# First version of a diagonal (row) LSTM with group norm and residual, raw engine programs with hand-placed semaphores and two image chains

A Trainium2 kernel in raw Bass, reviewed for correctness before it was run.

## The reference

~~~python
import numpy as np
import jax
import jax.numpy as jnp
def _softmax(x, axis=-1):
    return jax.nn.softmax(x, axis=axis)
def _gelu(x):
    return jax.nn.gelu(x, approximate=True)
def _silu(x):
    return jax.nn.silu(x)
def _sigmoid(x):
    return jax.nn.sigmoid(x)
def _layernorm(x, axis=-1, eps=1e-5):
    m = jnp.mean(x, axis=axis, keepdims=True)
    v = jnp.var(x, axis=axis, keepdims=True)
    return (x - m) / jnp.sqrt(v + eps)
def _scatter_add(tgt, idx, src, axis=0):
    return tgt.at[idx].add(src)
def _segment_sum(src, seg, n):
    return jax.ops.segment_sum(src, seg, n)
kernel_name = 'mk_conv_preact_d1_conv_nchw128_6e3da5'
def setup_inputs(seed: int = 0):
    np.random.seed(seed)
    _w = jnp.asarray
    def _rec_inputs():
        import jax
        import jax.numpy as jnp
        _gk = jax.random.key(seed)
        x = 7.22e-05 + 1 * jax.random.normal(jax.random.fold_in(_gk, 1), (16, 128, 64, 64), jnp.float32)
        return x
    x = _rec_inputs()
    def _L0_conv_setup():
        import jax, jax.numpy as jnp
        import numpy as np
        from jax import lax
        HIDDEN = 128
        def skew(x):
            B, C, H, W = x.shape
            Ws = W + H - 1
            rows = jnp.arange(H)[:, None]
            cols = jnp.arange(Ws)[None, :]
            src = cols - rows
            valid = (src >= 0) & (src < W)
            idx = jnp.clip(src, 0, W - 1)[None, None]
            g = jnp.take_along_axis(x, jnp.broadcast_to(idx, (B, C, H, Ws)), axis=3)
            return jnp.where(valid[None, None], g, jnp.zeros((), x.dtype))
        def unskew(y, W):
            B, C, H, Ws = y.shape
            idx = (jnp.arange(W)[None, :] + jnp.arange(H)[:, None])[None, None]
            return jnp.take_along_axis(y, jnp.broadcast_to(idx, (B, C, H, W)), axis=3)
        key = jax.random.key(seed)
        k1, k2, k3 = jax.random.split(key, 3)
        C = HIDDEN
        x = jax.random.normal(k1, (16, C, 64, 64), dtype=jnp.float32)
        w_is = jax.random.normal(k2, (4 * C, C), dtype=jnp.float32) * (1.0 / np.sqrt(C))
        b_is = jnp.zeros((4 * C,), dtype=jnp.float32)
        w_ss = jax.random.normal(k3, (4 * C, C, 2), dtype=jnp.float32) * (1.0 / np.sqrt(2 * C))
        b_ss = jnp.zeros((4 * C,), dtype=jnp.float32)
        return {'x': x, 'w_is': w_is, 'b_is': b_is, 'w_ss': w_ss, 'b_ss': b_ss}
    _L0_conv_all = _L0_conv_setup()
    _L0_conv_in = {k: v for k, v in _L0_conv_all.items() if k in ('w_is', 'b_is', 'w_ss', 'b_ss', )}
    del _L0_conv_all
    return {
        "x": x,
        "L0_conv_w_is": _L0_conv_in["w_is"],
        "L0_conv_b_is": _L0_conv_in["b_is"],
        "L0_conv_w_ss": _L0_conv_in["w_ss"],
        "L0_conv_b_ss": _L0_conv_in["b_ss"],
    }
def reference(x, L0_conv_w_is, L0_conv_b_is, L0_conv_w_ss, L0_conv_b_ss):
    import jax
    import jax.numpy as jnp
    def _L0_conv_ref(x, w_is, b_is, w_ss, b_ss):
        import jax, jax.numpy as jnp
        import numpy as np
        from jax import lax
        HIDDEN = 128
        def skew(x):
            B, C, H, W = x.shape
            Ws = W + H - 1
            rows = jnp.arange(H)[:, None]
            cols = jnp.arange(Ws)[None, :]
            src = cols - rows
            valid = (src >= 0) & (src < W)
            idx = jnp.clip(src, 0, W - 1)[None, None]
            g = jnp.take_along_axis(x, jnp.broadcast_to(idx, (B, C, H, Ws)), axis=3)
            return jnp.where(valid[None, None], g, jnp.zeros((), x.dtype))
        def unskew(y, W):
            B, C, H, Ws = y.shape
            idx = (jnp.arange(W)[None, :] + jnp.arange(H)[:, None])[None, None]
            return jnp.take_along_axis(y, jnp.broadcast_to(idx, (B, C, H, W)), axis=3)
        B, C, H, W = x.shape
        xs = skew(x)
        i_s = jnp.einsum('oi,bihw->bohw', w_is, xs) + b_is[None, :, None, None]
        def step(carry, ist):
            h, c = carry
            h_shift = jnp.pad(h, ((0, 0), (0, 0), (1, 0)))[:, :, :-1]
            s_s = jnp.einsum('oi,bih->boh', w_ss[:, :, 0], h_shift) + jnp.einsum('oi,bih->boh', w_ss[:, :, 1], h) + b_ss[None, :, None]
            gates = ist + s_s
            ofi = jax.nn.sigmoid(gates[:, :3 * C])
            o, f, ig = (ofi[:, :C], ofi[:, C:2 * C], ofi[:, 2 * C:])
            g = jnp.tanh(gates[:, 3 * C:])
            c_new = f * c + ig * g
            h_new = o * jnp.tanh(c_new)
            return ((h_new, c_new), h_new)
        h0 = jnp.zeros((B, C, H), dtype=x.dtype)
        c0 = jnp.zeros((B, C, H), dtype=x.dtype)
        i_s_t = jnp.moveaxis(i_s, 3, 0)
        _, hs = lax.scan(step, (h0, c0), i_s_t)
        out = jnp.moveaxis(hs, 0, 3)
        return unskew(out, W)
    def _gn(v, G=32, eps=1e-5):
        B_, C_, H_, W_ = v.shape
        g = v.reshape(B_, G, C_ // G, H_, W_)
        m = jnp.mean(g, axis=(2, 3, 4), keepdims=True)
        s = jnp.var(g, axis=(2, 3, 4), keepdims=True)
        return ((g - m) / jnp.sqrt(s + eps)).reshape(v.shape)
    def _ln_c(v, eps=1e-6):
        m = jnp.mean(v, axis=1, keepdims=True)
        s = jnp.var(v, axis=1, keepdims=True)
        return (v - m) / jnp.sqrt(s + eps)
    def _ln_t(v, eps=1e-5):
        m = jnp.mean(v, axis=-1, keepdims=True)
        s = jnp.var(v, axis=-1, keepdims=True)
        return (v - m) / jnp.sqrt(s + eps)
    def _to_tokens(v):
        B_, C_, H_, W_ = v.shape
        return v.reshape(B_, C_, H_ * W_).transpose(0, 2, 1)
    def _from_tokens(t, like):
        B_, C_, H_, W_ = like.shape
        return t.transpose(0, 2, 1).reshape(B_, C_, H_, W_)
    x = x + _L0_conv_ref(_gn(x), L0_conv_w_is, L0_conv_b_is, L0_conv_w_ss, L0_conv_b_ss)
    return x
_drawn_inputs = setup_inputs
def setup_inputs(seed=0):
    import zlib
    import numpy as np
    out = dict(_drawn_inputs(seed))
    spreads = {'L0_conv_b_is': (0.0, 0.1), 'L0_conv_b_ss': (0.0, 0.1)}
    factors = {}
    for name, (base, spread) in spreads.items():
        noise = np.random.default_rng([zlib.crc32(name.encode()), seed]).standard_normal(out[name].shape)
        drawn = base * np.exp(spread * noise) if base else spread * noise
        out[name] = jnp.asarray(drawn.astype(out[name].dtype))
    for name, factor in factors.items():
        out[name] = (out[name] * factor).astype(out[name].dtype)
    return out
~~~

## The kernel

A first version; none has passed the check yet.

The kernel group-normalises x, runs the skewed LSTM over 127 diagonals in blocks of four steps, and adds x to the hidden state. Sixteen images form two chains of eight, so that one chain's engine work can overlap the other's. Weights, inputs and hidden state are each split into two fp16 parts; every weight row is scaled by a power of two that the activation's `scale` undoes. Only the rows a block needs are computed. Rows that have not yet reached their first pixel share one state, which is copied into newly added rows.

~~~python
from contextlib import ExitStack
import concourse.bass as bass
from concourse import mybir
P = 128
C = 128
H = W = 64
NB = 16
CH = 2
B = NB // CH
G = 4
Q = 4
STEPS = H + W - 1
GROUP = 4
GN_EPS = 1e-5
SUB = 512
XBUF = 3
HBUF = 2
F32 = mybir.dt.float32
F16 = mybir.dt.float16
I32 = mybir.dt.int32
ALU = mybir.AluOpType
ACT = mybir.ActivationFunctionType
AX_X = mybir.AxisListType.X
def plan_blocks():
    blocks = []
    t = 0
    while t < STEPS:
        if t < H:
            lo, hi = 0, min(t + Q, H - 1)
        else:
            lo, hi = t - (W - 1), H - 1
        blocks.append((t, min(Q, STEPS - t), lo, hi - lo + 1))
        t += Q
    return blocks
BLOCKS = plan_blocks()
NBLK = len(BLOCKS)
OFFSET = [0]
for _t, _n, _lo, _rows in BLOCKS:
    OFFSET.append(OFFSET[-1] + _n * B * _rows)
TOTAL = OFFSET[-1]
MAXBLK = Q * B * H
def diagonal_lstm_program(nc, x, x_diag, w_all, b_is, b_ss, ident16, group_mean, out_diag):
    with ExitStack() as ctx:
        def sb(name, shape, dt):
            return ctx.enter_context(nc.sbuf_tensor(name, shape, dt))
        def sem(name):
            return ctx.enter_context(nc.semaphore(name))
        banks = [[ctx.enter_context(nc.psum_tensor(f"gate_{c}_{g}", [P, 512], F32)) for g in range(G)]
                 for c in range(CH)]
        w_nat = sb("w_nat", [P, G, 3, C], F32)
        w_scaled = sb("w_scaled", [P, G, 3 * C], F32)
        w_split = sb("w_split", [P, 2, G, 3, C], F16)
        w_t = sb("w_t", [P, 2, G, 3, C], F16)
        ident = sb("ident", [P, P], F16)
        gmean = sb("gmean", [P, P], F32)
        bias_in = sb("bias_in", [P, 2, G], F32)
        bias = sb("bias", [P, G], F32)
        row_max = sb("row_max", [P, G], F32)
        row_exp = sb("row_exp", [P, G], I32)
        up = sb("up", [P, G], F32)
        down = sb("down", [P, G], F32)
        stage = sb("stage", [P, 2, H * W], F32)
        stats = sb("stats", [P, H * W // SUB, 6], F32)
        moments = sb("moments", [P, CH, B, 2], F32)
        dev = sb("dev", [P, CH, 6, B], F32)
        mean = sb("mean", [P, CH, B], F32)
        rstd = sb("rstd", [P, CH, B], F32)
        x_raw = sb("x_raw", [P, CH, XBUF, MAXBLK], F32)
        x_norm = sb("x_norm", [P, CH, MAXBLK], F32)
        x_hi = sb("x_hi", [P, CH, HBUF, MAXBLK], F16)
        x_lo = sb("x_lo", [P, CH, HBUF, MAXBLK], F16)
        h_hi = sb("h_hi", [P, CH, B, H + 1], F16)
        h_lo = sb("h_lo", [P, CH, B, H + 1], F16)
        cell = sb("cell", [P, CH, B, H], F32)
        h_out = sb("h_out", [P, CH, MAXBLK], F32)
        act_f = sb("act_f", [P, CH, B * H], F32)
        act_i = sb("act_i", [P, CH, B * H], F32)
        act_g = sb("act_g", [P, CH, B * H], F32)
        act_o = sb("act_o", [P, CH, B * H], F32)
        tanh_c = sb("tanh_c", [P, CH, B * H], F32)
        s_consts = sem("consts_loaded")
        s_weights = sem("weights_loaded")
        s_stage = [sem(f"stage_loaded_{j}") for j in range(2)]
        s_stage_read = sem("stage_read")
        s_setup = sem("vector_setup_done")
        s_wsplit = sem("weights_split")
        s_wtrans = sem("weights_transposed")
        s_wready = sem("weights_ready")
        s_gm_in = sem("moments_ready")
        s_gm_out = sem("group_moments_ready")
        s_var = sem("variance_ready")
        s_std = sem("std_ready")
        s_init = sem("state_zeroed")
        s_x = [[sem(f"x_loaded_{c}_{j}") for j in range(XBUF)] for c in range(CH)]
        s_store = [[sem(f"out_stored_{c}_{j}") for j in range(XBUF)] for c in range(CH)]
        s_norm_ts = sem("x_scaled")
        s_norm = [sem(f"x_normalised_{c}") for c in range(CH)]
        s_xhi = [sem(f"x_hi_ready_{c}") for c in range(CH)]
        s_xlo = [sem(f"x_lo_ready_{c}") for c in range(CH)]
        s_pre = [[sem(f"gate_sum_{g}_{c}") for g in "figo"] for c in range(CH)]
        s_act = [[sem(f"gate_{g}_{c}") for g in "figo"] for c in range(CH)]
        s_fc = [sem(f"fc_ig_{c}") for c in range(CH)]
        s_c = [sem(f"cell_ready_{c}") for c in range(CH)]
        s_tc = [sem(f"tanh_cell_{c}") for c in range(CH)]
        s_h = [sem(f"h_ready_{c}") for c in range(CH)]
        s_hhi = [sem(f"h_hi_ready_{c}") for c in range(CH)]
        s_hlo = [sem(f"h_lo_ready_{c}") for c in range(CH)]
        s_new = [sem(f"new_rows_set_{c}") for c in range(CH)]
        s_out = [sem(f"out_added_{c}") for c in range(CH)]
        def block_ap(buf, k):
            _, n, _, rows = BLOCKS[k]
            return buf[:, 0:n * B * rows].rearrange("p (s b r) -> p s b r", s=n, b=B)
        def step_cols(buf, rows, i):
            n = B * rows
            return buf[:, bass.ds(i * n, n)]
        block = ctx.enter_context(nc.Block())
        @block.sync
        def _(sp):
            sp.dma_start(w_nat[:], w_all).then_inc(s_weights, 16)
            sp.dma_start(bias_in[:, 0, :], b_is).then_inc(s_weights, 16)
            sp.dma_start(bias_in[:, 1, :], b_ss).then_inc(s_weights, 16)
            sp.dma_start(ident[:], ident16).then_inc(s_consts, 16)
            sp.dma_start(gmean[:], group_mean).then_inc(s_consts, 16)
            for m in range(NB):
                if m >= 2:
                    sp.wait_ge(s_stage_read, m - 1)
                sp.dma_start(stage[:, m % 2, :], x[m]).then_inc(s_stage[m % 2], 16)
            def load(c, k):
                n = OFFSET[k + 1] - OFFSET[k]
                j = k % XBUF
                if k >= XBUF:
                    sp.wait_ge(s_store[c][j], 16 * (k // XBUF))
                sp.dma_start(x_raw[:, c, j, 0:n], x_diag[c, :, OFFSET[k]:OFFSET[k + 1]]).then_inc(s_x[c][j], 16)
            def store(c, k):
                t0, n, _, _ = BLOCKS[k]
                sp.wait_ge(s_out[c], t0 + n)
                size = OFFSET[k + 1] - OFFSET[k]
                sp.dma_start(out_diag[c, :, OFFSET[k]:OFFSET[k + 1]],
                             x_raw[:, c, k % XBUF, 0:size]).then_inc(s_store[c][k % XBUF], 16)
            for k in range(XBUF - 1):
                for c in range(CH):
                    load(c, k)
            for k in range(NBLK):
                if k + XBUF - 1 < NBLK:
                    if k == 0:
                        for c in range(CH):
                            load(c, XBUF - 1)
                    else:
                        for c in range(CH):
                            store(c, k - 1)
                        for c in range(CH):
                            load(c, k + XBUF - 1)
                elif k > 0:
                    for c in range(CH):
                        store(c, k - 1)
            for c in range(CH):
                store(c, NBLK - 1)
            for c in range(CH):
                for j in range(XBUF):
                    sp.wait_ge(s_store[c][j], 16 * len(range(j, NBLK, XBUF)))
        @block.vector
        def _(dve):
            done = [0]
            def link(ins):
                done[0] += 1
                ins.then_inc(s_setup, 1)
                dve.wait_ge(s_setup, done[0])
            nc.vector.memset(h_hi[:], 0.0)
            nc.vector.memset(h_lo[:], 0.0)
            nc.vector.memset(cell[:], 0.0).then_inc(s_init, 1)
            dve.wait_ge(s_weights, 48)
            nc.vector.tensor_tensor(bias[:], bias_in[:, 0, :], bias_in[:, 1, :], ALU.add)
            link(nc.vector.tensor_reduce(row_max[:], w_nat[:].rearrange("p g s i -> p g (s i)"), AX_X, ALU.max,
                                         apply_absolute_value=True))
            link(nc.vector.tensor_scalar(row_max[:], row_max[:], 2.0 ** -110, None, ALU.max))
            link(nc.vector.tensor_scalar(row_exp[:], row_max[:].bitcast(I32), 0x7F800000, None, ALU.bitwise_and))
            link(nc.vector.tensor_scalar(up[:].bitcast(I32), row_exp[:], -1.0, float(267 << 23), ALU.mult, ALU.add))
            link(nc.vector.tensor_scalar(down[:].bitcast(I32), row_exp[:], float(13 << 23), None, ALU.subtract))
            for g in range(G):
                nc.vector.tensor_scalar(w_scaled[:, g, :], w_nat[:, g].rearrange("p s i -> p (s i)"),
                                        up[:, g:g + 1], None, ALU.mult)
                last = nc.vector.tensor_scalar(w_split[:, 0, g].rearrange("p s i -> p (s i)"),
                                               w_nat[:, g].rearrange("p s i -> p (s i)"),
                                               up[:, g:g + 1], None, ALU.mult)
            link(last)
            last = nc.vector.tensor_tensor(w_split[:, 1].rearrange("p g s i -> p (g s i)"),
                                           w_scaled[:].rearrange("p g n -> p (g n)"),
                                           w_split[:, 0].rearrange("p g s i -> p (g s i)"), ALU.subtract)
            last.then_inc(s_wsplit, 1)
            wt = w_t[:].rearrange("p l g s i -> p (l g s i)")
            dve.wait_ge(s_wtrans, 1)
            for n in range(3):
                last = nc.vector.tensor_copy(wt[:, 1024 * n:1024 * n + 1024], banks[0][n][:].bitcast(F16))
            last.then_inc(s_wready, 1)
            def image_stats(m):
                c, b = divmod(m, B)
                dve.wait_ge(s_stage[m % 2], 16 * (m // 2 + 1))
                for n in range(H * W // SUB):
                    last = nc.vector.bn_stats(stats[:, n, :], stage[:, m % 2, n * SUB:(n + 1) * SUB])
                last.then_inc(s_stage_read, 1)
                dve.wait_ge(s_stage_read, m + 1)
                link(nc.vector.bn_aggr(moments[:, c, b, :], stats[:].rearrange("p n k -> p (n k)")))
            def group_stats(c):
                d = dev[:, c]
                link(nc.vector.tensor_copy(d[:, 0, :], moments[:, c, :, 0]))
                nc.vector.tensor_copy(d[:, 1, :], moments[:, c, :, 1]).then_inc(s_gm_in, 1)
                dve.wait_ge(s_gm_out, 2 * c + 1)
                link(nc.vector.tensor_copy(mean[:, c, :], banks[c][3][:, 0:B]))
                link(nc.vector.tensor_tensor(d[:, 2, :], d[:, 0, :], mean[:, c, :], ALU.subtract))
                link(nc.vector.tensor_tensor(d[:, 2, :], d[:, 2, :], d[:, 2, :], ALU.mult))
                dve.wait_ge(s_gm_in, 2 * c + 1)
                nc.vector.tensor_tensor(d[:, 1, :], d[:, 1, :], d[:, 2, :], ALU.add).then_inc(s_gm_in, 1)
                dve.wait_ge(s_gm_out, 2 * c + 2)
                nc.vector.tensor_scalar(d[:, 3, :], banks[c][3][:, 16:16 + B], GN_EPS, None,
                                        ALU.add).then_inc(s_var, 1)
                dve.wait_ge(s_std, c + 1)
                link(nc.vector.reciprocal(d[:, 5, :], d[:, 4, :]))
                link(nc.vector.tensor_tensor(d[:, 4, :], d[:, 5, :], d[:, 5, :], ALU.mult))
                link(nc.vector.tensor_tensor(d[:, 4, :], d[:, 4, :], d[:, 3, :], ALU.mult))
                link(nc.vector.tensor_scalar(d[:, 4, :], d[:, 4, :], -0.5, 1.5, ALU.mult, ALU.add))
                link(nc.vector.tensor_tensor(rstd[:, c, :], d[:, 5, :], d[:, 4, :], ALU.mult))
            n_ts = [0]
            def normalise(c, k):
                t0, n, lo, rows = BLOCKS[k]
                dve.wait_ge(s_x[c][k % XBUF], 16 * (k // XBUF + 1))
                if k > 0:
                    n_prev = BLOCKS[k - 1][0] + BLOCKS[k - 1][1]
                    dve.wait_ge(s_xhi[c], n_prev)
                    dve.wait_ge(s_xlo[c], n_prev)
                src = block_ap(x_raw[:, c, k % XBUF], k)
                dst = block_ap(x_norm[:, c], k)
                for b in range(B):
                    last = nc.vector.tensor_scalar(dst[:, :, b, :], src[:, :, b, :], mean[:, c, b:b + 1],
                                                   rstd[:, c, b:b + 1], ALU.subtract, ALU.mult)
                left = [(s, t0 + s + 1) for s in range(n) if t0 < H and t0 + s + 1 < lo + rows]
                if left:
                    n_ts[0] += 1
                    last.then_inc(s_norm_ts, 1)
                    dve.wait_ge(s_norm_ts, n_ts[0])
                    for s, r in left:
                        last = nc.vector.memset(dst[:, s, :, r - lo:rows], 0.0)
                last.then_inc(s_norm[c], 1)
            def new_rows(c, k):
                if k == 0 or BLOCKS[k - 1][2] + BLOCKS[k - 1][3] >= H:
                    return
                t0, _, _, rows = BLOCKS[k]
                old = BLOCKS[k - 1][3]
                more = rows - old
                dve.wait_ge(s_hlo[c], t0)
                for buf, first in ((h_hi[:, c], 1), (h_lo[:, c], 1), (cell[:, c], 0)):
                    state = buf[:, :, first + old - 1:first + old]
                    last = nc.vector.tensor_copy(buf[:, :, first + old:first + rows],
                                                 state.to_broadcast([P, B, more]))
                last.then_inc(s_new[c], 1)
            def cell_update(c, k, i):
                t0, n, lo, rows = BLOCKS[k]
                cols = B * rows
                v = lambda buf: buf[:, c, 0:cols].rearrange("p (b r) -> p b r", b=B)
                cc = cell[:, c, :, lo:lo + rows]
                dve.wait_ge(s_act[c][0], i + t0 + 1)
                nc.vector.tensor_tensor(v(act_f), v(act_f), cc, ALU.mult)
                dve.wait_ge(s_act[c][2], i + t0 + 1)
                nc.vector.tensor_tensor(act_g[:, c, 0:cols], act_g[:, c, 0:cols], act_i[:, c, 0:cols],
                                        ALU.mult).then_inc(s_fc[c], 1)
                dve.wait_ge(s_fc[c], i + t0 + 1)
                nc.vector.tensor_tensor(cc, v(act_f), v(act_g), ALU.add).then_inc(s_c[c], 1)
            def hidden(c, k, i):
                t0, n, lo, rows = BLOCKS[k]
                cols = B * rows
                h_view = step_cols(h_out[:, c], rows, i)
                hv = h_view.rearrange("p (b r) -> p b r", b=B)
                if k > 0:
                    dve.wait_ge(s_out[c], t0)
                dve.wait_ge(s_tc[c], i + t0 + 1)
                nc.vector.tensor_tensor(h_view, act_o[:, c, 0:cols], tanh_c[:, c, 0:cols],
                                        ALU.mult).then_inc(s_h[c], 1)
                dve.wait_ge(s_h[c], i + t0 + 1)
                hi = h_hi[:, c, :, lo + 1:lo + 1 + rows]
                nc.vector.tensor_copy(hi, hv).then_inc(s_hhi[c], 1)
                dve.wait_ge(s_hhi[c], i + t0 + 1)
                nc.vector.tensor_tensor(h_lo[:, c, :, lo + 1:lo + 1 + rows], hv, hi,
                                        ALU.subtract).then_inc(s_hlo[c], 1)
            for m in range(NB):
                image_stats(m)
                if m % B == B - 1:
                    group_stats(m // B)
            for c in range(CH):
                normalise(c, 0)
            for k in range(NBLK):
                for c in range(CH):
                    new_rows(c, k)
                if k + 1 < NBLK:
                    for c in range(CH):
                        normalise(c, k + 1)
                with dve.Fori(0, BLOCKS[k][1]) as i:
                    for c in range(CH):
                        cell_update(c, k, i)
                        hidden(c, k, i)
        @block.scalar
        def _(act):
            for c in range(CH):
                act.wait_ge(s_var, c + 1)
                nc.scalar.activation(dev[:, c, 4, :], dev[:, c, 3, :], ACT.Sqrt).then_inc(s_std, 1)
            def split_high(c, k, i):
                _, _, _, rows = BLOCKS[k]
                nc.scalar.copy(step_cols(x_hi[:, c, k % HBUF], rows, i),
                               step_cols(x_norm[:, c], rows, i)).then_inc(s_xhi[c], 1)
            def gates(c, k, i):
                t0, n, lo, rows = BLOCKS[k]
                cols = B * rows
                for g, (buf, func) in enumerate(((act_f, ACT.Sigmoid), (act_i, ACT.Sigmoid),
                                                 (act_g, ACT.Tanh), (act_o, ACT.Sigmoid))):
                    act.wait_ge(s_pre[c][g], i + t0 + 1)
                    nc.scalar.activation(buf[:, c, 0:cols], banks[c][g][:, 0:cols], func, bias=bias[:, g:g + 1],
                                         scale=down[:, g:g + 1]).then_inc(s_act[c][g], 1)
            def tanh_cell(c, k, i):
                t0, n, lo, rows = BLOCKS[k]
                act.wait_ge(s_c[c], i + t0 + 1)
                nc.scalar.activation(tanh_c[:, c, 0:B * rows].rearrange("p (b r) -> p b r", b=B),
                                     cell[:, c, :, lo:lo + rows], ACT.Tanh).then_inc(s_tc[c], 1)
            for c in range(CH):
                act.wait_ge(s_norm[c], 1)
                for i in range(BLOCKS[0][1]):
                    split_high(c, 0, i)
            for k in range(NBLK):
                nxt = k + 1 < NBLK
                if nxt:
                    for c in range(CH):
                        act.wait_ge(s_norm[c], k + 2)
                        if k > 0:
                            act.wait_ge(s_pre[c][3], BLOCKS[k][0])
                steps = BLOCKS[k][1]
                ahead = BLOCKS[k + 1][1] if nxt else 0
                with act.Fori(0, steps) as i:
                    for c in range(CH):
                        gates(c, k, i)
                        tanh_cell(c, k, i)
                        if ahead == steps:
                            split_high(c, k + 1, i)
                if nxt and ahead != steps:
                    for c in range(CH):
                        for i in range(ahead):
                            split_high(c, k + 1, i)
        @block.gpsimd
        def _(pool):
            def split_low(c, k, i, n_hi):
                _, _, _, rows = BLOCKS[k]
                pool.wait_ge(s_xhi[c], n_hi)
                nc.gpsimd.tensor_tensor(step_cols(x_lo[:, c, k % HBUF], rows, i), step_cols(x_norm[:, c], rows, i),
                                        step_cols(x_hi[:, c, k % HBUF], rows, i), ALU.subtract).then_inc(s_xlo[c], 1)
            def add_x(c, k, i):
                t0, _, _, rows = BLOCKS[k]
                pool.wait_ge(s_h[c], i + t0 + 1)
                here = step_cols(x_raw[:, c, k % XBUF], rows, i)
                nc.gpsimd.tensor_tensor(here, here, step_cols(h_out[:, c], rows, i), ALU.add).then_inc(s_out[c], 1)
            for c in range(CH):
                for i in range(BLOCKS[0][1]):
                    split_low(c, 0, i, i + 1)
            for k in range(NBLK):
                nxt = k + 1 < NBLK
                steps = BLOCKS[k][1]
                ahead = BLOCKS[k + 1][1] if nxt else 0
                if nxt:
                    for c in range(CH):
                        pool.wait_ge(s_norm[c], k + 2)
                with pool.Fori(0, steps) as i:
                    for c in range(CH):
                        add_x(c, k, i)
                        if ahead == steps:
                            split_low(c, k + 1, i, i + BLOCKS[k + 1][0] + 1)
                if nxt and ahead != steps:
                    for c in range(CH):
                        for i in range(ahead):
                            split_low(c, k + 1, i, i + BLOCKS[k + 1][0] + 1)
        @block.tensor
        def _(pe):
            pe.wait_ge(s_consts, 32)
            pe.wait_ge(s_wsplit, 1)
            n = 0
            for l in range(2):
                for g in range(G):
                    for s in range(3):
                        dst = banks[0][n // 8][:].bitcast(F16)[:, (n % 8) * C:(n % 8 + 1) * C]
                        last = nc.tensor.transpose(dst, w_split[:, l, g, s, :], ident[:])
                        n += 1
            last.then_inc(s_wtrans, 1)
            for c in range(CH):
                for v, col in ((0, 0), (1, 16)):
                    pe.wait_ge(s_gm_in, 2 * c + v + 1)
                    nc.tensor.matmul(banks[c][3][:, col:col + B], gmean[:], dev[:, c, v, :],
                                     start=True, stop=True).then_inc(s_gm_out, 1)
            pe.wait_ge(s_wready, 1)
            pe.wait_ge(s_var, CH)
            pe.wait_ge(s_init, 1)
            IS, SHIFT, OWN = 0, 1, 2
            def input_products(c, k, i):
                t0, n, lo, rows = BLOCKS[k]
                cols = B * rows
                hi = step_cols(x_hi[:, c, k % HBUF], rows, i)
                low = step_cols(x_lo[:, c, k % HBUF], rows, i)
                for g in range(G):
                    dst = banks[c][g][:, 0:cols]
                    nc.tensor.matmul(dst, w_t[:, 0, g, IS, :], hi, start=True, stop=False)
                    nc.tensor.matmul(dst, w_t[:, 1, g, IS, :], hi, start=False, stop=False)
                    nc.tensor.matmul(dst, w_t[:, 0, g, IS, :], low, start=False, stop=False)
            def state_products(c, k):
                t0, n, lo, rows = BLOCKS[k]
                cols = B * rows
                views = {}
                for part, first in ((SHIFT, lo), (OWN, lo + 1)):
                    views[part] = (h_hi[:, c, :, first:first + rows], h_lo[:, c, :, first:first + rows])
                for g in range(G):
                    dst = banks[c][g][:, 0:cols].rearrange("p (b r) -> p b r", b=B)
                    for part in (SHIFT, OWN):
                        hi, low = views[part]
                        nc.tensor.matmul(dst, w_t[:, 0, g, part, :], hi, start=False, stop=False)
                        nc.tensor.matmul(dst, w_t[:, 1, g, part, :], hi, start=False, stop=False)
                        last = nc.tensor.matmul(dst, w_t[:, 0, g, part, :], low, start=False, stop=part == OWN)
                    last.then_inc(s_pre[c][g], 1)
            made = [0] * CH
            for k in range(NBLK):
                t0, n, lo, rows = BLOCKS[k]
                for c in range(CH):
                    pe.wait_ge(s_xlo[c], t0 + n)
                    if k > 0 and BLOCKS[k - 1][2] + BLOCKS[k - 1][3] < H:
                        made[c] += 1
                        pe.wait_ge(s_new[c], made[c])
                if k == 0:
                    first, start = 1, 1
                    for c in range(CH):
                        input_products(c, k, 0)
                        state_products(c, k)
                else:
                    first = 0
                with pe.Fori(first, n) as i:
                    for c in range(CH):
                        pe.wait_ge(s_act[c][3], i + t0)
                        input_products(c, k, i)
                        pe.wait_ge(s_hlo[c], i + t0)
                        state_products(c, k)
def _diagonal_index():
    import numpy as np
    image, row, col = [], [], []
    for t0, n, lo, rows in BLOCKS:
        t, b, r = np.meshgrid(np.arange(t0, t0 + n), np.arange(B), np.arange(lo, lo + rows), indexing="ij")
        image.append(b.ravel())
        row.append(r.ravel())
        col.append((t - r).ravel())
    image, row, col = (np.concatenate(a) for a in (image, row, col))
    return image, row, col, (col >= 0) & (col < W)
def kernel(x, L0_conv_w_is, L0_conv_b_is, L0_conv_w_ss, L0_conv_b_ss):
    import numpy as np
    import concourse.bacc as bacc
    from concourse.bass_utils import run_bass_kernel_spmd
    x = np.asarray(x)
    w_is, b_is, w_ss, b_ss = (np.asarray(a) for a in (L0_conv_w_is, L0_conv_b_is, L0_conv_w_ss, L0_conv_b_ss))
    order = [1, 2, 3, 0]
    parts = np.stack([w_is, w_ss[:, :, 0], w_ss[:, :, 1]], axis=1)
    w_all = parts.reshape(G, C, 3, C)[order].transpose(1, 0, 2, 3)
    image, row, col, pixel = _diagonal_index()
    chains = x.reshape(CH, B, C, H, W)
    x_diag = np.zeros((CH, C, TOTAL), x.dtype)
    for c in range(CH):
        x_diag[c][:, pixel] = chains[c][image[pixel], :, row[pixel], col[pixel]].T
    arrays = {
        "x": np.ascontiguousarray(x.reshape(NB, C, H * W)),
        "x_diag": x_diag,
        "w_all": np.ascontiguousarray(w_all),
        "b_is": np.ascontiguousarray(b_is.reshape(G, C)[order].T),
        "b_ss": np.ascontiguousarray(b_ss.reshape(G, C)[order].T),
        "ident16": np.eye(P, dtype=np.float16),
        "group_mean": np.kron(np.eye(C // GROUP), np.full((GROUP, GROUP), 1.0 / GROUP)).astype(np.float32),
    }
    nc = bacc.Bacc("TRN2", target_bir_lowering=False, num_devices=1)
    args = [nc.dram_tensor(f"in_{n}", a.shape, mybir.dt.from_np(a.dtype), kind="ExternalInput").ap()
            for n, a in arrays.items()]
    args.append(nc.dram_tensor("out_diag", (CH, C, TOTAL), F32, kind="ExternalOutput").ap())
    diagonal_lstm_program(nc, *args)
    result = run_bass_kernel_spmd(nc, [{f"in_{n}": a for n, a in arrays.items()}], core_ids=[0])
    got = result.results[0]["out_diag"]
    out = np.empty((CH, B, C, H, W), got.dtype)
    for c in range(CH):
        out[c][image[pixel], :, row[pixel], col[pixel]] = got[c][:, pixel].T
    return out.reshape(NB, C, H, W)
~~~

## The check

The check is the build for the chip, then a run in the instruction-level simulator with its race detector on. The run must end, and the outputs must be finite and agree with the reference within bounds. The ways it can end:

A. it passes
B. a data race: two accesses to the same memory (SBUF, PSUM or DRAM) that nothing orders, a PSUM bank conflict among them
C. a semaphore race: a wait that different increments can meet, or an increment or clear that is not ordered with a wait and can change what the wait sees
D. deadlock or hang: instructions wait on each other for ever, whether the build finds the cycle, the simulator stops, or the run times out
E. NaN or inf turns up in an output or on the way
F. wrong values: finite, but they differ from the reference by more than the check allows
G. a read of memory that was never written or still holds another tile's data, or an access out of bounds
H. the build refuses the kernel: no space, an operand or instruction that the hardware rules do not allow, or a check of the builder such as low-precision accumulation
I. the chip stops the program with an error

## The review, before the run

**Space.** The SBUF tensors sum to about 202,600 bytes per partition. The largest are `x_raw` 49,152, `stage` 32,768, and `x_norm`, `x_hi`, `x_lo`, `h_out` at 16,384 each. The Trainium skill's SBUF page gives about 208 KiB (212,992 bytes) usable, so this fits. PSUM uses exactly eight 2 KiB banks. The listing declares 65 semaphores against the 256 on the core, of which some are reserved.

**PSUM banks.** The transposes fill `banks[0][0..2]` with 8 × 128 fp16 each, and DVE copies them out before `s_wready`. The group matmuls use only `banks[c][3]`. The second one, at column 16, waits for `s_gm_in` = 2c+2, which follows the linked copy of `mean`. The main loop starts after `s_wready`, `s_var >= 2` and `s_init`.

At step t, `pe.wait_ge(s_act[c][3], i + t0)` means all four gates of step t−1 have been read. One `start=True` opens each bank's group, and the eight later matmuls cover the same columns (at most 8·64 = 512). ScalarE reads bank g only after `s_pre[c][g]`.

**Hidden state.** PE waits `s_hlo[c] >= t` before its state products. DVE overwrites `h_hi` only after `s_tc >= t+1`. ScalarE issues that tanh after all four `s_pre` waits, so PE has finished reading.

`act_f`, `act_i`, `act_g`, `act_o` and `tanh_c` are rewritten only after a chain through `s_hlo` and PE. The same-engine read-after-write pairs on DVE are closed by `link`, `s_stage_read`, `s_fc`, `s_h`, `s_hhi`, `s_hlo` or a round trip through another engine; `s_norm_ts` orders the memset in `normalise` after the writes it overwrites.

**Input buffers.**
- `x_norm` is single. `normalise(c, k+1)` waits for `s_xhi` and `s_xlo` at t0+n of block k, so both readers are done.
- `x_hi` has two slots. ScalarE waits `s_pre[c][3] >= BLOCKS[k][0]` before writing block k+1 over block k−1. GpSimd's `x_lo` write follows `s_xhi`, so it inherits that order.
- `x_raw` has three slots. `load(c, k)` waits for 16·(k//3) stores. For k = 31 that is 160, from blocks 1, 4, …, 28, and store 28 is issued just before.
- `h_out` is reused only after `s_out[c] >= t0`.
- `stage` reuse waits for `s_stage_read >= m-1`, which counts image m−2.

**Progress.** DVE at block k needs the splits of block k, which ScalarE and GpSimd make during block k−1 from data normalised before that loop. Block 0's splits stand outside the loops. The 4-to-3 step change at block 31 takes the `ahead != steps` path, giving `s_xlo` = 127, which PE awaits. PE runs step 0 statically and `Fori(1, n)` continues with waits of 1 and up. No cycle was found. `s_weights` (48) and `s_consts` (32) are awaited only at full totals, and each other semaphore's increments come in one order.

**Geometry.** Block t0 < 64 holds rows 0..min(t0+4, 63). Its last old row, t0, is still before its first pixel at time t0−1, so `new_rows` copies the right state. That state is uniform over rows and images, because x is zeroed there and the row above is also before its first pixel. In the second half, rows past column 63 feed only other such columns. `h` index 0 stays zero for the row-0 shift. PE counts `s_new` under the same condition as DVE.

**Gate order and weights.** `order = [1, 2, 3, 0]` gives f, i, g, o and matches the activations. Index 1 is the shifted tap and index 2 the row's own tap, as in the reference.

**Numerics.** `up` = 2^(140−e) and `down` = 2^(e−140), so scaled rows stay below 2^14, inside fp16. The clamp at 2^-110 keeps both exponents legal, and the integer steps are multiples of 2^23, exact in fp32. Group variance adds the squared mean difference, and the Newton step for `rstd` is right. Only the low·low products are dropped.

**Uninitialised reads.** State is memset, each block loads exactly the columns it uses, and the padding in `x_diag` is zero.

**Least trust.** The build surface deserves the least: register-valued waits and slices inside per-engine `Fori`, the integer immediate to `bitwise_and`, the flattened `bn_aggr` input, and `to_broadcast`. After that comes the reliance on in-order completion, such as `act_i` being covered by `s_act[c][2]`.

Chances: A 0.68, B 0.08, C 0.03, D 0.04, E 0.01, F 0.05, G 0.02, H 0.08, I 0.01.

Forecast: A.

## The result

The version passed the check.

## Why

The check passed. No earlier try and no run with a part left out is shown, so the reasons below come from the code. Each slip named is not run.

**PSUM reuse across steps.** Each chain has four banks, and every step writes all of them. From step 1 on, PE issues `pe.wait_ge(s_act[c][3], i + t0)` before `input_products`. ScalarE evaluates `figo` in order, so count t on the last gate means all four banks of step t−1 have been read. Waiting on `s_act[c][0]` instead would have let PE write banks that ScalarE had yet to read.

**Hidden state.** PE reads `h_hi` and `h_lo` after `pe.wait_ge(s_hlo[c], i + t0)`. In `hidden`, DVE overwrites them only after `dve.wait_ge(s_tc[c], i + t0 + 1)`; `new_rows` writes rows that no earlier step read. That tanh follows all four `s_pre` waits on ScalarE, so PE's reads for the step are over. `s_hlo` is the last of the three increments in `hidden`; waiting on `s_h` would have exposed old fp16 halves.

**Buffers shared by blocks.** Row counts differ between blocks, so step i of one block occupies other columns than step i of the next. The waits therefore cover whole blocks:
- `x_norm`: `s_xhi` and `s_xlo` at `n_prev`.
- `x_hi`: `act.wait_ge(s_pre[c][3], BLOCKS[k][0])`; `x_lo` inherits this through `s_xhi`.
- `h_out`: `dve.wait_ge(s_out[c], t0)`.

Without the last wait, a longer chain would still order `hidden` after GpSimd's reads: each `add_x` of a block precedes, in GpSimd's program order, the chain's last `split_low` for the next block, which PE awaits through `s_xlo`. The explicit wait states that order directly.

**DMA counts.** The Trainium skill's DMA page says that two transfers in flight on one semaphore can meet a wait before the first has landed, and asks for one semaphore per in-flight slot. `s_x` and `s_store` are indexed by chain and slot, and `s_stage` by parity. A slot's next load waits for the store of its previous block: for block 31 the wait is 160, and blocks 1, 4, …, 28 are ten stores of 16. The weight and constant loads share semaphores, but are awaited only at their totals, 48 and 32.

**Same-engine scalars.** `up`, `mean` and `rstd` are per-partition scalars that DVE writes and later reads. Each is closed by `link`, which waits for the write's own increment.

**Rows before their first pixel.** The reference pads with zero after normalisation. The kernel normalises the zero padding too, giving −mean·rstd, then resets it with `nc.vector.memset(dst[:, s, :, r - lo:rows], 0.0)`. That memset is ordered by `s_norm_ts`. Biases are nonzero, so these rows evolve, but identically. `new_rows` copies the last old row, t0, whose first pixel comes at time t0. Starting added rows from zero would have given wrong values. Padding past column 63 is not reset, but feeds only other such positions.

**Scaling.** `up` is 2^(140−e) and `down` is 2^(e−140), so they cancel exactly; scaled weights stay below 2^14. Only low·low products are dropped.

The pass does not show the error margin or the run time. Nor does it show which order edges the race detector derived, for example that `s_act[c][2]` covers the earlier write of `act_i`.

## On a chip

No run on a chip is shown. The Trainium skill's ScalarE page says the activation tables meet per-function error budgets and are not fp32-exact; with no run on a chip shown, the error that Sigmoid and Tanh build up over 127 steps on silicon remains open. The code refines only the Sqrt result, by a Newton step on `rstd`.

## The review in hindsight

The forecast was right. What decided it was following each reused buffer to its last reader: `s_act[c][3]` for the banks, `s_tc` back through the four `s_pre` waits for `h_hi`, and whole-block waits for `x_norm`, `x_hi` and `h_out`. The 4-to-3 step change at block 31, where the code takes the `ahead != steps` path, was also counted out.

Two places were thinner than the verdict needed. The DMA semaphores were largely settled by "each other semaphore's increments come in one order", without the reason why a DMA semaphore's increments do. The reason is that the slot waits leave at most one transfer in flight per semaphore; the review's count for block 31 shows this for `x_raw`, but `stage` got only its reuse order.

The uniform state of rows before their first pixel was justified by "x is zeroed there" without quoting the memset or noting that normalising the zero padding makes it nonzero first.

The doubts about the build surface, such as register-valued waits and `to_broadcast`, were reasonable to leave open because no line of the kernel could settle them. The pass settles them for this build.

## What to carry to other kernels

When a buffer's layout changes from block to block, order its reuse against every reader of the whole block that last used that storage, not against the same step index. For DMA, check that each semaphore has at most one transfer in flight or is awaited only at the full total. When padding passes through a normalisation, check what it becomes, and either reset it or show that it feeds no kept output.
